# A change to a kernel

A Trainium2 kernel in Tile for eight cores. Each change is traced through the code before it is run; then its result is given, and at the end why.

## The inputs

From the reference program:

~~~python
kernel_name = 'mk_adaln_d1_jaxref_r8_64adff'
~~~

The reference program's inputs, by name, type and shape, before any split over the cores:

~~~text
L0_attn_x: bfloat16 [4, 512, 256]
L0_attn_B: bfloat16 [128, 256]
L0_attn_C: bfloat16 [256, 128]
L0_attn_D: bfloat16 [256]
L0_ffn_gate_w: bfloat16 [8, 256]
L0_ffn_w1: bfloat16 [8, 512, 256]
L0_ffn_w2: bfloat16 [8, 256, 512]
L0_ffn_w3: bfloat16 [8, 512, 256]
L0_c: bfloat16 [4, 256]
L0_wmod: bfloat16 [256, 1536]
~~~

## The kernel

This version passes the check below.

~~~python
from contextlib import ExitStack
from concourse import mybir
import concourse.bass as bass
from concourse.libnrt import PhysicalAddress, get_dma_mask_from_physical, logical_to_physical_core_id
ACT = mybir.ActivationFunctionType
ALU = mybir.AluOpType
AX = mybir.AxisListType
ENG = mybir.EngineType
BF = mybir.dt.bfloat16
F32 = mybir.dt.float32
U32 = mybir.dt.uint32
I32 = mybir.dt.int32
CAP = 96
ORDER = """
gE P0_0 P0_1 G0a P1_0 gA P1_1 P3_0 xe0aA G0b P3_1 xe0bA den xe0bD kp1 P2_1 P2_0 kp2 U1_1 G1 si_1 xe0aD most U1_0
rden U3_0 kp3 xe1D gS kp4 xe1A G2 sm si_0 U1_2 xe2D U1_3 xe2A gt ac_0 si_3 cw gM si_2 id0 G3 id1 U3_2 U3_1 xe3D ac_1
ac_2 PT_6 xe3A pt_6 U1_4 PT_1 PT_2 PT_0 U3_3 load ac_3 pt_1 pt_2 DN_1 si_4 cs_1 DN_2 cs_2 yb_1 U3_4 pt_0 C_1 PT_4
yb_2 C_2 ac_4 PT_3 pt_3 DN_3 pt_4 U1_6 cs_0 si_6 DN_0 cs_6 cs_3 yb_3 C_3 cs_4 DN_4 U1_5 yb_0 U3_5 yb_4 C_4 si_5 ac_5
PT_7 U1_7 PT_5 U3_6 pt_7 U3_7 si_7 pt_5 ac_6 cs_7 cs_5 DN_5 ac_7 DN_6 yb_5 DN_7 yb_6 C_5 C_0 yb_7 C_6 C_7
"""
GROUPS = [list(range(8))]
def input_shard_spec():
    return {
        "L0_attn_x": (("core_a", "core_b"), "hbm", None),
        "L0_c": (("core_a", "core_b"), None),
    }
def route(arm):
    rank = arm.logical % 8
    base = arm.logical - rank
    phys = [logical_to_physical_core_id(base + r, arm.node_id_4, trn_type="TRN2") for r in range(8)]
    assert phys[rank] == arm.pa.phys, (arm, phys)
    masks = [get_dma_mask_from_physical(p, phys[0]) for p in phys]
    total = sum(bin(m).count("1") for m in masks)
    to0 = PhysicalAddress.from_phys(phys[0], node_id=arm.node_id_4)
    return rank, to0, masks[rank], total
def kernel(tc, ins, outs):
    nc = tc.nc
    x, c = ins["L0_attn_x"], ins["L0_c"]
    Bw, Cw, Dw = ins["L0_attn_B"], ins["L0_attn_C"], ins["L0_attn_D"]
    gw, wmod = ins["L0_ffn_gate_w"], ins["L0_wmod"]
    w1, w2, w3 = ins["L0_ffn_w1"], ins["L0_ffn_w2"], ins["L0_ffn_w3"]
    out = outs[0]
    PE, DVE, SC, POOL, SP = nc.tensor, nc.vector, nc.scalar, nc.gpsimd, nc.sync
    with ExitStack() as es:
        sb = es.enter_context(tc.sbuf_pool(name="sb", bufs=1))
        wk = es.enter_context(tc.sbuf_pool(name="wk", bufs=8))
        ov = es.enter_context(tc.sbuf_pool(name="ov", bufs=2))
        pg = es.enter_context(tc.psum_pool(name="pg", bufs=3))
        pb = es.enter_context(tc.psum_pool(name="pb", bufs=4))
        po = es.enter_context(tc.psum_pool(name="po", bufs=1))
        es.enter_context(tc.manual_schedule())
        def tile(shape, dt, name):
            return sb.tile(shape, dt, name=name)
        def gbank(shape, dt, name):
            return pg.tile(shape, dt, name=name, tag="g")
        def bbank(shape, dt, name):
            return pb.tile(shape, dt, name=name, tag="b")
        def obank(shape, dt, name):
            return po.tile(shape, dt, name=name, tag="o")
        xs = tile([128, 2, 256], BF, "xs")
        cr = tile([2, 128], BF, "cr")
        wa = tile([128, 2, 768], BF, "wa")
        wb = tile([128, 2, 512], BF, "wb")
        gbw = tile([128, 2, 256], BF, "gbw")
        Bn = tile([128, 256], BF, "Bn")
        Cn = tile([128, 2, 128], BF, "Cn")
        gn = tile([9, 256], BF, "gn")
        W1 = [tile([128, 2, 2560], BF, "W1_0"), tile([128, 2, 1536], BF, "W1_1")]
        W3 = [tile([128, 2, 2560], BF, "W3_0"), tile([128, 2, 1536], BF, "W3_1")]
        W2 = [tile([128, 4, 1280], BF, "W2_0"), tile([128, 4, 512], BF, "W2_1"), tile([128, 4, 256], BF, "W2_2")]
        def place(W, firsts, e):
            n = max(m for m, f in enumerate(firsts) if f <= e)
            return W[n], e - firsts[n]
        def up_w(W, e, hb, j):
            w, k = place(W, (0, 5), e)
            return w[:, hb, k * 512 + j * 128:k * 512 + (j + 1) * 128]
        def down_w(e, j):
            w, k = place(W2, (0, 5, 7), e)
            return w[:, j, k * 256:(k + 1) * 256]
        wmv = wmod[:, :].rearrange("(k p) n -> p k n", p=128)
        w1f = w1[:, :, :].rearrange("e i h -> (e i) h")
        w3f = w3[:, :, :].rearrange("e i h -> (e i) h")
        w2f = w2[:, :, :].rearrange("e h i -> (e h) i")
        warm = tile([128, 512], BF, "warm")
        dummy = tile([128, 1], BF, "dummy")
        DVE.memset(warm[:], 0.0)
        SC.activation(dummy[:], warm[:, 0:1], ACT.Silu)
        SP.dma_start(out=xs[:], in_=x[0].rearrange("(t p) d -> p t d", p=128))
        SP.dma_start(out=wa[:, 0], in_=wmv[:, 0, 0:768])
        SP.dma_start(out=cr[:], in_=c[0].rearrange("(k p) -> k p", p=128))
        SP.dma_start(out=wa[:, 1], in_=wmv[:, 1, 0:768])
        SP.dma_start(out=Bn[:], in_=Bw[:, :])
        SP.dma_start(out=wb[:], in_=wmv[:, :, 768:1280])
        SP.dma_start(out=Cn[:], in_=Cw[:, :].rearrange("(p k) n -> p k n", k=2))
        SP.dma_start_transpose(out=W1[0][:], in_=w1f[0:2560, :])
        SP.dma_start_transpose(out=W3[0][:], in_=w3f[0:2560, :])
        SP.dma_start_transpose(out=W2[0][:], in_=w2f[0:1280, :])
        SP.dma_start_transpose(out=W1[1][:], in_=w1f[2560:4096, :])
        SP.dma_start_transpose(out=W3[1][:], in_=w3f[2560:4096, :])
        SP.dma_start_transpose(out=W2[1][:], in_=w2f[1280:1792, :])
        SP.dma_start_transpose(out=W2[2][:], in_=w2f[1792:2048, :])
        wps = gbank([128, 512], F32, "wps")
        def fill(n, w=512):
            for _ in range(n):
                PE.matmul(wps[:, 0:w], warm[:, 0:128], warm[:, 0:w], start=True, stop=True)
        mhalf = tile([128, 2], F32, "mhalf")
        idf = tile([128, 128], F32, "idf")
        idb = tile([128, 128], BF, "idb")
        ones = tile([128, 128], BF, "ones")
        tri = tile([128, 128], BF, "tri")
        iot = tile([128, 8], F32, "iot")
        kx = tile([128, 2, 2, 8], F32, "kx")
        iob = tile([128, CAP], F32, "iob")
        POOL.memset(mhalf[:], -0.5)
        POOL.memset(idf[:], 0.0)
        POOL.affine_select(out=idf[:], in_=idf[:], compare_op=ALU.not_equal, fill=1.0,
                           base=0, pattern=[[-1, 128]], channel_multiplier=1)
        POOL.tensor_copy(idb[:], idf[:])
        POOL.dma_start(out=gn[0:8, :], in_=gw[:, :])
        POOL.dma_start(out=gn[8:9, :], in_=Dw[:].unsqueeze(0))
        POOL.memset(ones[:], 1.0)
        sc = tile([128, 2], BF, "sc")
        cps = bbank([128, 2], BF, "cps")
        fill(6)
        PE.transpose(cps[:], cr[:], idb[0:2, 0:2])
        SC.activation(sc[:], cps[:], ACT.Silu)
        fill(1)
        st1 = tile([128, 2, 6], F32, "st1")
        mv1 = tile([128, 2, 2], F32, "mv1")
        ve1 = tile([128, 2], F32, "ve1")
        rs1 = tile([128, 2], F32, "rs1")
        xn = tile([128, 2, 256], F32, "xn")
        mod = tile([128, 4, 2], F32, "mod")
        mod2 = tile([128, 2, 2], F32, "mod2")
        scb = tile([128, 2, 128], BF, "scb")
        gab = tile([128, 2, 2], F32, "gab")
        ca1 = tile([128, 2], F32, "ca1")
        gas = tile([128, 2, 2], F32, "gas")
        ga = tile([128, 2, 2], F32, "ga")
        gad = tile([128, 2], F32, "gad")
        for t in range(2):
            DVE.bn_stats(st1[:, t], xs[:, t])
        for t in range(2):
            DVE.bn_aggr(mv1[:, t], st1[:, t])
        DVE.tensor_scalar(ve1[:], mv1[:, :, 1], 1e-5, None, op0=ALU.add)
        POOL.tensor_tensor(rs1[:], ve1[:], mhalf[:], ALU.pow)
        POOL.affine_select(out=tri[:], in_=ones[:], compare_op=ALU.is_gt, fill=0.0,
                           base=0, pattern=[[1, 128]], channel_multiplier=-1)
        POOL.affine_select(out=tri[:], in_=tri[:], compare_op=ALU.not_equal, fill=-256.0,
                           base=0, pattern=[[-1, 128]], channel_multiplier=1)
        def modcols(w, cols):
            mps = bbank([128, len(cols)], F32, "mps")
            for n, col in enumerate(cols):
                for kb in range(2):
                    PE.matmul(mps[:, n:n + 1], w[:, kb, col], sc[:, kb:kb + 1], start=(kb == 0), stop=(kb == 1))
            return mps
        def block(j):
            return slice(j * 128, (j + 1) * 128)
        def xnorm(t):
            DVE.tensor_scalar(xn[:, t], xs[:, t], mv1[:, t, 0:1], rs1[:, t:t + 1],
                              op0=ALU.subtract, op1=ALU.mult)
        mpsA = modcols(wa, [block(n) for n in range(6)] + [slice(512 + k, 767 + k, 2) for k in range(2)])
        SC.activation(mod[:].rearrange("p a b -> p (a b)"), mpsA[:], ACT.Copy)
        SC.activation(gab[:].rearrange("p a b -> p (a b)"), mpsA[:, 4:8], ACT.Abs, scale=2.0)
        bt_ps = bbank([128, 256], BF, "bt_ps")
        for hb in range(2):
            PE.transpose(bt_ps[:, hb * 128:(hb + 1) * 128], Bn[:, hb * 128:(hb + 1) * 128], idb[:])
        BT = tile([128, 2, 128], F32, "BT")
        SC.activation(BT[:].rearrange("p a b -> p (a b)"), bt_ps[:], ACT.Copy)
        fill(1)
        xnorm(0)
        xnorm(1)
        DVE.tensor_scalar(ca1[:], mod[:, 1], 1.0, None, op0=ALU.add)
        DVE.tensor_scalar(gas[:], mod[:, 2:4], 0.0, 0.5, op0=ALU.is_ge, op1=ALU.subtract)
        DVE.scalar_tensor_tensor(ga[:], gab[:], 0.5, gas[:], op0=ALU.max, op1=ALU.mult)
        g_ps = bbank([128, 2, 10], BF, "g_ps")
        for hb in range(2):
            PE.transpose(g_ps[:, hb, 0:9], gn[:, hb * 128:(hb + 1) * 128], idb[0:9, 0:9])
        xT_ps = [gbank([128, 2, 128], F32, "xT_ps") for _ in range(2)]
        for t in range(2):
            for hb in range(2):
                PE.transpose(xT_ps[t][:, hb], xn[:, t, hb * 128:(hb + 1) * 128], idf[:])
        Cg = tile([128, 2, 128], BF, "Cg")
        dg = tile([128, 2, 128], F32, "dg")
        DVE.tensor_scalar(Cg[:, 0], Cn[:, 0], ga[:, 1, 0:1], None, op0=ALU.mult)
        POOL.tensor_scalar(Cg[:, 1], Cn[:, 1], ga[:, 1, 1:2], None, op0=ALU.mult)
        with nc.allow_non_contiguous_dma(reason="a block of columns"):
            POOL.dma_start(out=gbw[:], in_=wmv[:, :, 1280:1536])
        POOL.tensor_copy(scb[:], sc[:].unsqueeze(2).to_broadcast([128, 2, 128]))
        idg = [tile([128, 136], BF, f"idg{t}") for t in range(2)]
        for t in range(2):
            POOL.tensor_copy(idg[t][:, 0:128], idb[:])
        POOL.memset(kx[:], 1.0)
        POOL.iota(iot[:], pattern=[[1, 8]], base=0, channel_multiplier=0,
                  allow_small_or_imprecise_dtypes=True)
        POOL.iota(iob[:], pattern=[[1, CAP]], base=-256, channel_multiplier=0,
                  allow_small_or_imprecise_dtypes=True)
        gT = tile([128, 2, 9], F32, "gT")
        DVE.tensor_copy(gT[:], g_ps[:, :, 0:9])
        DVE.tensor_tensor(gad[:], ga[:, 0], gT[:, :, 8], ALU.mult)
        hT = tile([128, 2, 256], F32, "hT")
        for t in range(2):
            tok = slice(t * 128, (t + 1) * 128)
            if t == 1:
                for hb in range(2):
                    DVE.tensor_scalar(hT[:, hb, tok], xT_ps[t][:, hb], ca1[:, hb:hb + 1], mod[:, 0, hb:hb + 1],
                                      op0=ALU.mult, op1=ALU.add)
            else:
                for hb in range(2):
                    SC.activation(hT[:, hb, tok], xT_ps[t][:, hb], ACT.Identity, bias=mod[:, 0, hb:hb + 1],
                                  scale=ca1[:, hb:hb + 1])
        for hb in range(2):
            DVE.tensor_scalar(dg[:, hb], idb[:], gad[:, hb:hb + 1], None, op0=ALU.mult)
        mpsB = modcols(wb, [block(n) for n in range(4)])
        SC.activation(mod2[:].rearrange("p a b -> p (a b)"), mpsB[:], ACT.Copy)
        ct_ps = bbank([128, 256], F32, "ct_ps")
        for k in range(2):
            PE.matmul(ct_ps[:, k::2], Cg[:, k], idb[:], start=True, stop=True)
        CT = tile([128, 256], F32, "CT")
        DVE.tensor_copy(CT[:], ct_ps[:])
        stT = tile([128, 256], F32, "stT")
        for t in range(2):
            tok = slice(t * 128, (t + 1) * 128)
            st_ps = gbank([128, 128], F32, "st_ps")
            for hb in range(2):
                PE.matmul(st_ps[:], BT[:, hb], hT[:, hb, tok], start=(hb == 0), stop=(hb == 1))
            SC.activation(stT[:, tok], st_ps[:], ACT.Tanh)
        x1 = tile([128, 2, 256], F32, "x1")
        x1T = tile([128, 2, 256], F32, "x1T")
        st2 = tile([128, 2, 6], F32, "st2")
        mv2 = tile([128, 2, 2], F32, "mv2")
        ve2 = tile([128, 2], F32, "ve2")
        rs2 = tile([128, 2], F32, "rs2")
        at = [[bbank([128, 128], F32, "at") for _ in range(2)] for _ in range(2)]
        def atD(t):
            for hb in range(2):
                PE.matmul(at[t][hb][:], hT[:, hb, t * 128:(t + 1) * 128], dg[:, hb], start=True, stop=False)
        def atS(t, hb):
            PE.matmul(at[t][hb][:], stT[:, t * 128:(t + 1) * 128], CT[:, hb * 128:(hb + 1) * 128],
                      start=False, stop=True)
            DVE.tensor_tensor(x1[:, t, hb * 128:(hb + 1) * 128], at[t][hb][:],
                              xs[:, t, hb * 128:(hb + 1) * 128], ALU.add)
        def x1trans(t):
            x2 = gbank([128, 2, 128], F32, "x2")
            for hb in range(2):
                PE.transpose(x2[:, hb], x1[:, t, hb * 128:(hb + 1) * 128], idf[:])
            SC.activation(x1T[:, :, t * 128:(t + 1) * 128], x2[:], ACT.Copy)
        cb1 = tile([128, 2], F32, "cb1")
        gcs = tile([128, 2, 2, 8], F32, "gcs")
        gch = tile([128, 2, 2, 8], BF, "gch")
        gcl = tile([128, 2, 2, 8], BF, "gcl")
        gf = tile([128, 2, 8], F32, "gf")
        lb0 = tile([128, 8], F32, "lb0")
        DVE.tensor_scalar(cb1[:], mod2[:, 1], 1.0, None, op0=ALU.add)
        DVE.tensor_tensor(gcs[:, 1], gT[:, :, 0:8], mod2[:, 0].unsqueeze(2).to_broadcast([128, 2, 8]), ALU.mult)
        DVE.tensor_tensor(gcs[:, 0], gT[:, :, 0:8], cb1[:].unsqueeze(2).to_broadcast([128, 2, 8]), ALU.mult)
        DVE.tensor_copy(gch[:], gcs[:])
        DVE.tensor_tensor(gcl[:], gcs[:], gch[:], ALU.subtract)
        atD(0)
        mg_ps = obank([128, 2, 8], F32, "mg_ps")
        for hb in range(2):
            PE.matmul(mg_ps[:], ones[:], gch[:, :, hb], start=(hb == 0), stop=False)
        for hb in range(2):
            PE.matmul(mg_ps[:], ones[:], gcl[:, :, hb], start=False, stop=(hb == 1))
        DVE.scalar_tensor_tensor(gf[:], mg_ps[:, 0:1].to_broadcast([128, 2, 8]), -1.0 / 256, gcs[:, 0],
                                 op0=ALU.mult, op1=ALU.add)
        atS(0, 0)
        atS(0, 1)
        DVE.bn_stats(st2[:, 0], x1[:, 0])
        atD(1)
        atS(1, 0)
        atS(1, 1)
        DVE.bn_stats(st2[:, 1], x1[:, 1])
        x1trans(0)
        x1trans(1)
        DVE.bn_aggr(mv2[:, 0], st2[:, 0])
        DVE.tensor_copy(lb0[:], mg_ps[:, 1])
        DVE.bn_aggr(mv2[:, 1], st2[:, 1])
        DVE.tensor_scalar(ve2[:], mv2[:, :, 1], 1e-5, None, op0=ALU.add)
        POOL.tensor_tensor(rs2[:], ve2[:], mhalf[:], ALU.pow)
        lr = bbank([128, 2, 8], F32, "lr")
        for t in range(2):
            for hb in range(2):
                PE.matmul(lr[:, t], x1T[:, hb, t * 128:(t + 1) * 128], gf[:, hb],
                          start=(hb == 0), stop=(hb == 1))
        oacc = obank([128, 512], F32, "oacc")
        PE.matmul(oacc[:], idf[:], x1[:].rearrange("p t d -> p (t d)"), start=True, stop=False)
        sh = [128, 2, 2, 8]
        lg = tile([128, 2, 8], F32, "lg")
        m8 = tile([128, 2, 8], F32, "m8")
        i8 = tile([128, 2, 8], U32, "i8")
        nmr = tile([128, 2], F32, "nmr")
        xn2b = tile([128, 2, 256], BF, "xn2b")
        oh = tile(sh, BF, "oh")
        la = tile([128, 2, 8], F32, "la")
        dd = tile(sh, F32, "dd")
        ff = tile(sh, F32, "ff")
        kp = tile(sh, F32, "kp")
        dm = tile(sh, F32, "dm")
        th = tile(sh, F32, "th")
        den = tile(sh, F32, "den")
        sm = tile([128, 2, 2], F32, "sm")
        gt = tile([128, 2, 2], F32, "gt")
        cw = tile(sh, F32, "cw")
        f2 = lambda a: a[:].rearrange("p a b e -> p (a b e)")
        mb = m8[:, :, 0:2].unsqueeze(3).to_broadcast(sh)
        lb = lg[:].unsqueeze(2).to_broadcast(sh)
        for t in range(2):
            DVE.scalar_tensor_tensor(lg[:, t], lr[:, t], rs2[:, t:t + 1], lb0[:], op0=ALU.mult, op1=ALU.add)
        SC.activation(la[:], lg[:], ACT.Abs)
        for t in range(2):
            DVE.max(m8[:, t], lg[:, t])
        DVE.scalar_tensor_tensor(nmr[:], mv2[:, :, 0], -1.0, rs2[:], op0=ALU.mult, op1=ALU.mult)
        for t in range(2):
            SC.activation(xn2b[:, t], x1[:, t], ACT.Identity, bias=nmr[:, t:t + 1], scale=rs2[:, t:t + 1])
        for t in range(2):
            DVE.max_index(i8[:, t], m8[:, t], lg[:, t])
        DVE.tensor_tensor(dd[:], lb, mb, ALU.subtract)
        DVE.tensor_tensor(oh[:], iot[:].unsqueeze(1).unsqueeze(1).to_broadcast(sh),
                          i8[:, :, 0:2].unsqueeze(3).to_broadcast(sh), ALU.is_equal)
        pos = bbank([128, 2, 8], F32, "pos")
        for k in range(2):
            PE.matmul(pos[:, 0], tri[:], oh[:, 0, k], start=(k == 0), stop=(k == 1))
        for k in range(2):
            PE.matmul(pos[:, 1], ones[:], oh[:, 0, k], start=(k == 0), stop=False)
        for k in range(2):
            PE.matmul(pos[:, 1], tri[:], oh[:, 1, k], start=False, stop=(k == 1))
        DVE.tensor_scalar(f2(dm), f2(dd), 0.0, None, op0=ALU.min)
        SC.activation(f2(th), f2(dm), ACT.Tanh, scale=0.5)
        DVE.tensor_tensor(ff[:], la[:].unsqueeze(2).to_broadcast(sh), mb, ALU.max)
        DVE.tensor_scalar(kx[:, :, 1], oh[:, :, 0], -1.0, 1.0, op0=ALU.mult, op1=ALU.add)
        cnt_ps = bbank([128, 8], F32, "cnt_ps")
        for n in range(4):
            PE.matmul(cnt_ps[:], ones[:], oh[:, n // 2, n % 2], start=(n == 0), stop=(n == 3))
        P = [tile([128, 2, 2, CAP], BF, f"P{q}") for q in range(4)]
        posf = tile([128, 2, 8], F32, "posf")
        DVE.tensor_copy(posf[:], pos[:])
        def onehot(eng, e, t):
            eng.tensor_scalar(P[e // 2][:, t, e % 2], iob[:], posf[:, t, e:e + 1], None, op0=ALU.is_equal)
        for e in range(4, 8):
            for t in range(2):
                onehot(POOL, e, t)
        xe = [tile([128, 2, 2 * CAP], BF, f"xe{q}") for q in range(4)]
        most = tile([128, 1], I32, "most")
        gba = tile([128, 256], F32, "gba")
        gbs = tile([128, 256], F32, "gbs")
        gb = tile([128, 256], F32, "gb")
        xg, pt, cs, sg, hg, yg, pe1, pe3, pTp, yps, misc = ({} for _ in range(11))
        def gather(q, e0=0, e1=2):
            c0, c1 = e0 * CAP, e1 * CAP
            if e0 == 0:
                xg[q] = [gbank([128, 2 * CAP], F32, "xg") for _ in range(2)]
            for hb in range(2):
                for t in range(2):
                    PE.matmul(xg[q][hb][:, c0:c1], xn2b[:, t, hb * 128:(hb + 1) * 128],
                              P[q][:, t, e0:e1].rearrange("p e c -> p (e c)"), start=(t == 0), stop=(t == 1))
        def xe_act(q, e0=0, e1=2):
            c = slice(e0 * CAP, e1 * CAP)
            SC.activation(xe[q][:, 1, c], xg[q][1][:, c], ACT.Identity, bias=mod2[:, 0, 1:2], scale=cb1[:, 1:2])
        def xe_dve(q, e0=0, e1=2):
            c = slice(e0 * CAP, e1 * CAP)
            DVE.tensor_scalar(xe[q][:, 0, c], xg[q][0][:, c], cb1[:, 0:1], mod2[:, 0, 0:1],
                              op0=ALU.mult, op1=ALU.add)
        def half(e, W):
            p = bbank([128, 4 * CAP], F32, "p")
            for j in range(4):
                for hb in range(2):
                    PE.matmul(p[:, j * CAP:(j + 1) * CAP], up_w(W, e, hb, j),
                              xe[e // 2][:, hb, (e % 2) * CAP:(e % 2 + 1) * CAP],
                              start=(hb == 0), stop=(hb == 1))
            return p
        def up1(e):
            pe1[e] = half(e, W1)
        def silu(e):
            sg[e] = wk.tile([128, 4 * CAP], BF, name="s", tag="s")
            SC.activation(sg[e][:], pe1[e][:], ACT.Silu)
        def up3(e):
            pe3[e] = half(e, W3)
        def act(e):
            hg[e] = wk.tile([128, 4 * CAP], BF, name="h", tag="h")
            DVE.tensor_tensor(hg[e][:], sg[e][:], pe3[e][:], ALU.mult)
        def ptrans(e):
            pTp[e] = gbank([CAP, 2, 136], F32, "pT")
            for t in range(2):
                PE.matmul(pTp[e][:, t], P[e // 2][:, t, e % 2], idg[t][:], start=True, stop=True)
        def ptcopy(e):
            pt[e] = wk.tile([CAP, 2, 136], BF, name="pt", tag="pt")
            SC.activation(pt[e][:], pTp[e][:], ACT.Copy)
        def slotgate(e):
            cs[e] = wk.tile([CAP, 1], F32, name="cs", tag="cs")
            DVE.tensor_tensor(cs[e][:], pt[e][:, 0, 128 + e:129 + e], pt[e][:, 1, 128 + e:129 + e], ALU.add)
        def down(e):
            yps[e] = gbank([CAP, 256], F32, "ye")
            for j in range(4):
                PE.matmul(yps[e][:], hg[e][:, j * CAP:(j + 1) * CAP], down_w(e, j), start=(j == 0), stop=(j == 3))
        def yscale(e):
            yg[e] = wk.tile([CAP, 256], BF, name="yb", tag="yb")
            DVE.scalar_tensor_tensor(yg[e][:], yps[e][:], cs[e][:], gb[0:CAP], op0=ALU.mult, op1=ALU.mult)
        last = [w for w in ORDER.split() if w[:2] == "C_"][-1]
        def combine(e):
            for t in range(2):
                PE.matmul(oacc[:, t * 256:(t + 1) * 256], pt[e][:, t, 0:128], yg[e][:],
                          start=False, stop=(last == f"C_{e}" and t == 1))
        def gate_rows():
            misc["gb"] = bbank([128, 256], F32, "gbps")
            for kb in range(2):
                PE.matmul(misc["gb"][:], scb[:, kb], gbw[:, kb], start=(kb == 0), stop=(kb == 1))
        def load_most():
            misc["full"] = nc.values_load(
                most[0:1, 0:1], engines=[ENG.PE, ENG.DVE, ENG.Activation], min_val=0, max_val=256,
                skip_runtime_bounds_check_because="it counts some of 256 tokens")
        steps = {
            "most": lambda: DVE.tensor_reduce(most[:], cnt_ps[:], axis=AX.X, op=ALU.max),
            "load": load_most,
            "G0a": lambda: gather(0, 0, 1), "G0b": lambda: gather(0, 1, 2),
            "xe0aA": lambda: xe_act(0, 0, 1), "xe0bA": lambda: xe_act(0, 1, 2),
            "xe0aD": lambda: xe_dve(0, 0, 1), "xe0bD": lambda: xe_dve(0, 1, 2),
            "gE": gate_rows,
            "gA": lambda: SC.activation(gba[:], misc["gb"][:], ACT.Abs, scale=2.0),
            "gS": lambda: DVE.tensor_scalar(gbs[:], misc["gb"][:], 0.0, 0.5, op0=ALU.is_ge, op1=ALU.subtract),
            "gM": lambda: DVE.scalar_tensor_tensor(gb[:], gba[:], 0.5, gbs[:], op0=ALU.max, op1=ALU.mult),
            "kp1": lambda: DVE.scalar_tensor_tensor(f2(kp), f2(ff), -0.02, f2(dd), op0=ALU.mult, op1=ALU.is_le),
            "den": lambda: DVE.tensor_scalar(f2(den), f2(th), -1.0, 1.0, op0=ALU.mult, op1=ALU.add),
            "kp2": lambda: DVE.tensor_tensor(f2(kp), f2(kp), f2(kx), ALU.mult),
            "rden": lambda: DVE.reciprocal(f2(den), f2(den)),
            "kp3": lambda: DVE.scalar_tensor_tensor(f2(kp), f2(th), 1.0, f2(kp), op0=ALU.add, op1=ALU.mult),
            "kp4": lambda: DVE.tensor_tensor(f2(kp), f2(kp), f2(den), ALU.mult),
            "sm": lambda: DVE.tensor_reduce(sm[:], kp[:], axis=AX.X, op=ALU.add),
            "gt": lambda: DVE.reciprocal(gt[:], sm[:]),
            "cw": lambda: DVE.tensor_tensor(cw[:], oh[:], gt[:].unsqueeze(3).to_broadcast(sh), ALU.mult),
            "id0": lambda: DVE.tensor_tensor(idg[0][:, 128:136], cw[:, 0, 0], cw[:, 0, 1], ALU.add),
            "id1": lambda: DVE.tensor_tensor(idg[1][:, 128:136], cw[:, 1, 0], cw[:, 1, 1], ALU.add),
        }
        for q in range(1, 4):
            steps[f"G{q}"] = lambda q=q: gather(q)
            steps[f"xe{q}A"] = lambda q=q: xe_act(q)
            steps[f"xe{q}D"] = lambda q=q: xe_dve(q)
        for e in range(8):
            for key, step in (("U1", up1), ("si", silu), ("U3", up3), ("ac", act), ("PT", ptrans), ("pt", ptcopy),
                              ("cs", slotgate), ("DN", down), ("yb", yscale), ("C", combine)):
                steps[f"{key}_{e}"] = lambda step=step, e=e: step(e)
            for t in range(2):
                steps[f"P{e}_{t}"] = lambda e=e, t=t: onehot(DVE, e, t)
        for w in ORDER.split():
            steps[w]()
        full = misc["full"]
        fin = [tile([128, 256], BF, f"fin{t}") for t in range(2)]
        for t in range(2):
            SC.activation(fin[t][:], oacc[:, t * 256:(t + 1) * 256], ACT.Copy)
        with tc.If(full > CAP):
            xo = tile([128, 2, 256], BF, "xo")
            for hb in range(2):
                xp = gbank([128, 256], BF, "xp")
                for t in range(2):
                    PE.transpose(xp[:, t * 128:(t + 1) * 128], xn2b[:, t, hb * 128:(hb + 1) * 128], idb[:])
                DVE.tensor_scalar(xo[:, hb], xp[:], cb1[:, hb:hb + 1], mod2[:, 0, hb:hb + 1],
                                  op0=ALU.mult, op1=ALU.add)
            zd = tile([128, 2, 256], F32, "zd")
            combf = tile([128, 2, 8], F32, "combf")
            DVE.memset(zd[:], 0.0)
            for t in range(2):
                DVE.tensor_copy(combf[:, t], idg[t][:, 128:136])
            for e in range(8):
                ha = []
                for j0 in (0, 2):
                    pd = []
                    for W in (W1, W3):
                        p = bbank([128, 2, 256], F32, "pd")
                        for j in range(2):
                            for hb in range(2):
                                PE.matmul(p[:, j], up_w(W, e, hb, j0 + j), xo[:, hb],
                                          start=(hb == 0), stop=(hb == 1))
                        pd.append(p)
                    sd = ov.tile([128, 2, 256], BF, name="sd", tag="sd")
                    SC.activation(sd[:], pd[0][:], ACT.Silu)
                    hd = ov.tile([128, 2, 256], BF, name="hd", tag="hd")
                    DVE.tensor_tensor(hd[:], sd[:], pd[1][:], ALU.mult)
                    ha.append(hd)
                for t in range(2):
                    yd = gbank([128, 256], F32, "yd")
                    for j in range(4):
                        PE.matmul(yd[:], ha[j // 2][:, j % 2, t * 128:(t + 1) * 128],
                                  down_w(e, j), start=(j == 0), stop=(j == 3))
                    DVE.scalar_tensor_tensor(zd[:, t], yd[:], combf[:, t, e:e + 1], zd[:, t],
                                             op0=ALU.mult, op1=ALU.add)
            for t in range(2):
                DVE.tensor_tensor(zd[:, t], zd[:, t], gb[:], ALU.mult)
                DVE.tensor_tensor(fin[t][:], zd[:, t], x1[:, t], ALU.add)
        every = [tile([128, 8, 256], BF, f"every{t}") for t in range(2)]
        ov = out[:, :, :].rearrange("b s d -> (b s) d").rearrange("(r t p) d -> t p r d", r=8, t=2)
        with tc.collective(replica_groups=GROUPS, shared_outs=[ev[:] for ev in every], sems=2) as cc:
            for arm in tc.SwitchCoreId([ENG.Pool, ENG.SP]):
                rank, to0, mask, total = route(arm)
                for t in range(2):
                    cc.remote_dma(every[t][:, rank], fin[t][:], remote_sem=cc.sems[t],
                                  pid=to0.pnc, routing_id=to0.rid, dma_engine_mask=mask)
                if rank == 0:
                    for t in range(2):
                        cc.wait_inc(cc.sems[t], total, acquire=[every[t][:]])
                        SP.dma_start(out=ov[t], in_=every[t][:])
~~~

## The check

Each version is built for the chip and then run in the instruction-level simulator with its race detector on. The run must end, and the outputs must be finite and agree with the reference within bounds. A version can fail by a data race, a semaphore race, a deadlock, NaN or inf, wrong values, a read of memory that it has not written, or a refusal by the build. The simulator fills memory that was never written with NaN and refuses most reads of bytes that still belong to an earlier tile. Tile gives a tile its slot at its first write; tiles of one tag take their slots in the order in which the code first writes them, while other ready work may be reordered; a deadlock over slots is found when the kernel is built. The race detector takes semaphore waits and drains, with what follows from them, as order. Queue order serves between TensorE's matmuls and transposes, except in the row-tile case below; on another engine it does not order a compute instruction's write after an earlier compute instruction's read, whatever the distance. It also counts as data races, when nothing orders them, two engines on one PSUM bank and 32-partition quadrant, reads included; two matmuls from different row tiles of one tiling mode into one bank and quadrant; and two Pool instructions in which different Q7 cores both read or both write the same 16 partitions, the cores being counted from each operand's start partition. A wait on an engine's compute instruction covers its earlier compute instructions. Most reads of SBUF or PSUM bytes last written under another tensor's name are refused, padding included.

## Change 1, to the kernel above

~~~diff
--- before.py
+++ after.py
@@ -12,11 +12,12 @@
 I32 = mybir.dt.int32
 CAP = 96
 ORDER = """
-gE P0_0 P0_1 G0a P1_0 gA P1_1 P3_0 xe0aA G0b P3_1 xe0bA den xe0bD kp1 P2_1 P2_0 kp2 U1_1 G1 si_1 xe0aD most U1_0
-rden U3_0 kp3 xe1D gS kp4 xe1A G2 sm si_0 U1_2 xe2D U1_3 xe2A gt ac_0 si_3 cw gM si_2 id0 G3 id1 U3_2 U3_1 xe3D ac_1
-ac_2 PT_6 xe3A pt_6 U1_4 PT_1 PT_2 PT_0 U3_3 load ac_3 pt_1 pt_2 DN_1 si_4 cs_1 DN_2 cs_2 yb_1 U3_4 pt_0 C_1 PT_4
-yb_2 C_2 ac_4 PT_3 pt_3 DN_3 pt_4 U1_6 cs_0 si_6 DN_0 cs_6 cs_3 yb_3 C_3 cs_4 DN_4 U1_5 yb_0 U3_5 yb_4 C_4 si_5 ac_5
-PT_7 U1_7 PT_5 U3_6 pt_7 U3_7 si_7 pt_5 ac_6 cs_7 cs_5 DN_5 ac_7 DN_6 yb_5 DN_7 yb_6 C_5 C_0 yb_7 C_6 C_7
+posf P5_0 P0_0 P0_1 P1_0 P4_1 G0a most P1_1 P2_1 xe0aD P2_0 G0b xe0aA P3_1 gE P6_1 P3_0 U1_0 G1 xe0bA ff xe0bD kp1
+den xe1D U1_1 kp2 gA xe1A P5_1 U3_1 gS P6_0 si_0 si_1 P4_0 U1_3 kp3 G2 rden xe2A kp4 xe2D P7_0 sm U1_2 ac_1 si_3
+si_2 gt P7_1 U3_3 load cw id0 id1 G3 U1_4 xe3D U3_2 gM xe3A ac_3 PT_2 pt_2 PT_0 PT_5 pt_5 cs_2 U3_0 PT_3 pt_0 U3_4
+pt_3 ac_0 cs_5 cs_0 PT_1 pt_1 PT_6 cs_3 pt_6 DN_1 DN_0 ac_2 cs_1 yb_1 si_4 DN_3 yb_0 C_1 C_0 cs_6 PT_4 yb_3 U1_5 C_3
+ac_4 pt_4 si_5 DN_4 U1_6 cs_4 U1_7 yb_4 C_4 U3_6 PT_7 U3_5 DN_2 si_6 U3_7 ac_6 si_7 ac_5 DN_5 pt_7 cs_7 yb_2 ac_7
+yb_5 DN_6 yb_6 DN_7 C_2 yb_7 C_6 C_5 C_7
 """
 GROUPS = [list(range(8))]
 def input_shard_spec():
@@ -230,6 +231,8 @@
         st2 = tile([128, 2, 6], F32, "st2")
         mv2 = tile([128, 2, 2], F32, "mv2")
         ve2 = tile([128, 2], F32, "ve2")
+        nm2 = tile([128, 2], F32, "nm2")
+        nmr = tile([128, 2], F32, "nmr")
         rs2 = tile([128, 2], F32, "rs2")
         at = [[bbank([128, 128], F32, "at") for _ in range(2)] for _ in range(2)]
         def atD(t):
@@ -277,7 +280,9 @@
         DVE.tensor_copy(lb0[:], mg_ps[:, 1])
         DVE.bn_aggr(mv2[:, 1], st2[:, 1])
         DVE.tensor_scalar(ve2[:], mv2[:, :, 1], 1e-5, None, op0=ALU.add)
+        DVE.tensor_scalar(nm2[:], mv2[:, :, 0], -1.0, None, op0=ALU.mult)
         POOL.tensor_tensor(rs2[:], ve2[:], mhalf[:], ALU.pow)
+        POOL.tensor_tensor(nmr[:], nm2[:], rs2[:], ALU.mult)
         lr = bbank([128, 2, 8], F32, "lr")
         for t in range(2):
             for hb in range(2):
@@ -289,7 +294,6 @@
         lg = tile([128, 2, 8], F32, "lg")
         m8 = tile([128, 2, 8], F32, "m8")
         i8 = tile([128, 2, 8], U32, "i8")
-        nmr = tile([128, 2], F32, "nmr")
         xn2b = tile([128, 2, 256], BF, "xn2b")
         oh = tile(sh, BF, "oh")
         la = tile([128, 2, 8], F32, "la")
@@ -307,17 +311,16 @@
         lb = lg[:].unsqueeze(2).to_broadcast(sh)
         for t in range(2):
             DVE.scalar_tensor_tensor(lg[:, t], lr[:, t], rs2[:, t:t + 1], lb0[:], op0=ALU.mult, op1=ALU.add)
+        for t in range(2):
+            SC.activation(xn2b[:, t], x1[:, t], ACT.Identity, bias=nmr[:, t:t + 1], scale=rs2[:, t:t + 1])
         SC.activation(la[:], lg[:], ACT.Abs)
         for t in range(2):
             DVE.max(m8[:, t], lg[:, t])
-        DVE.scalar_tensor_tensor(nmr[:], mv2[:, :, 0], -1.0, rs2[:], op0=ALU.mult, op1=ALU.mult)
-        for t in range(2):
-            SC.activation(xn2b[:, t], x1[:, t], ACT.Identity, bias=nmr[:, t:t + 1], scale=rs2[:, t:t + 1])
         for t in range(2):
             DVE.max_index(i8[:, t], m8[:, t], lg[:, t])
-        DVE.tensor_tensor(dd[:], lb, mb, ALU.subtract)
         DVE.tensor_tensor(oh[:], iot[:].unsqueeze(1).unsqueeze(1).to_broadcast(sh),
                           i8[:, :, 0:2].unsqueeze(3).to_broadcast(sh), ALU.is_equal)
+        DVE.tensor_tensor(dd[:], lb, mb, ALU.subtract)
         pos = bbank([128, 2, 8], F32, "pos")
         for k in range(2):
             PE.matmul(pos[:, 0], tri[:], oh[:, 0, k], start=(k == 0), stop=(k == 1))
@@ -327,19 +330,15 @@
             PE.matmul(pos[:, 1], tri[:], oh[:, 1, k], start=False, stop=(k == 1))
         DVE.tensor_scalar(f2(dm), f2(dd), 0.0, None, op0=ALU.min)
         SC.activation(f2(th), f2(dm), ACT.Tanh, scale=0.5)
-        DVE.tensor_tensor(ff[:], la[:].unsqueeze(2).to_broadcast(sh), mb, ALU.max)
         DVE.tensor_scalar(kx[:, :, 1], oh[:, :, 0], -1.0, 1.0, op0=ALU.mult, op1=ALU.add)
         cnt_ps = bbank([128, 8], F32, "cnt_ps")
         for n in range(4):
             PE.matmul(cnt_ps[:], ones[:], oh[:, n // 2, n % 2], start=(n == 0), stop=(n == 3))
         P = [tile([128, 2, 2, CAP], BF, f"P{q}") for q in range(4)]
         posf = tile([128, 2, 8], F32, "posf")
-        DVE.tensor_copy(posf[:], pos[:])
         def onehot(eng, e, t):
-            eng.tensor_scalar(P[e // 2][:, t, e % 2], iob[:], posf[:, t, e:e + 1], None, op0=ALU.is_equal)
-        for e in range(4, 8):
-            for t in range(2):
-                onehot(POOL, e, t)
+            at = pos if e == 0 else posf
+            eng.tensor_scalar(P[e // 2][:, t, e % 2], iob[:], at[:, t, e:e + 1], None, op0=ALU.is_equal)
         xe = [tile([128, 2, 2 * CAP], BF, f"xe{q}") for q in range(4)]
         most = tile([128, 1], I32, "most")
         gba = tile([128, 256], F32, "gba")
@@ -349,17 +348,19 @@
         def gather(q, e0=0, e1=2):
             c0, c1 = e0 * CAP, e1 * CAP
             if e0 == 0:
-                xg[q] = [gbank([128, 2 * CAP], F32, "xg") for _ in range(2)]
+                xg[q, e0] = [gbank([128, 2 * CAP], F32, "xg") for _ in range(2)]
+            else:
+                xg[q, e0] = [bbank([128, 2 * CAP], F32, "xg") for _ in range(2)]
             for hb in range(2):
                 for t in range(2):
-                    PE.matmul(xg[q][hb][:, c0:c1], xn2b[:, t, hb * 128:(hb + 1) * 128],
+                    PE.matmul(xg[q, e0][hb][:, c0:c1], xn2b[:, t, hb * 128:(hb + 1) * 128],
                               P[q][:, t, e0:e1].rearrange("p e c -> p (e c)"), start=(t == 0), stop=(t == 1))
         def xe_act(q, e0=0, e1=2):
             c = slice(e0 * CAP, e1 * CAP)
-            SC.activation(xe[q][:, 1, c], xg[q][1][:, c], ACT.Identity, bias=mod2[:, 0, 1:2], scale=cb1[:, 1:2])
+            SC.activation(xe[q][:, 1, c], xg[q, e0][1][:, c], ACT.Identity, bias=mod2[:, 0, 1:2], scale=cb1[:, 1:2])
         def xe_dve(q, e0=0, e1=2):
             c = slice(e0 * CAP, e1 * CAP)
-            DVE.tensor_scalar(xe[q][:, 0, c], xg[q][0][:, c], cb1[:, 0:1], mod2[:, 0, 0:1],
+            DVE.tensor_scalar(xe[q][:, 0, c], xg[q, e0][0][:, c], cb1[:, 0:1], mod2[:, 0, 0:1],
                               op0=ALU.mult, op1=ALU.add)
         def half(e, W):
             p = bbank([128, 4 * CAP], F32, "p")
@@ -402,7 +403,7 @@
                 PE.matmul(oacc[:, t * 256:(t + 1) * 256], pt[e][:, t, 0:128], yg[e][:],
                           start=False, stop=(last == f"C_{e}" and t == 1))
         def gate_rows():
-            misc["gb"] = bbank([128, 256], F32, "gbps")
+            misc["gb"] = gbank([128, 256], F32, "gbps")
             for kb in range(2):
                 PE.matmul(misc["gb"][:], scb[:, kb], gbw[:, kb], start=(kb == 0), stop=(kb == 1))
         def load_most():
@@ -410,6 +411,8 @@
                 most[0:1, 0:1], engines=[ENG.PE, ENG.DVE, ENG.Activation], min_val=0, max_val=256,
                 skip_runtime_bounds_check_because="it counts some of 256 tokens")
         steps = {
+            "posf": lambda: DVE.tensor_copy(posf[:], pos[:]),
+            "ff": lambda: DVE.tensor_tensor(ff[:], la[:].unsqueeze(2).to_broadcast(sh), mb, ALU.max),
             "most": lambda: DVE.tensor_reduce(most[:], cnt_ps[:], axis=AX.X, op=ALU.max),
             "load": load_most,
             "G0a": lambda: gather(0, 0, 1), "G0b": lambda: gather(0, 1, 2),
@@ -440,7 +443,7 @@
                               ("cs", slotgate), ("DN", down), ("yb", yscale), ("C", combine)):
                 steps[f"{key}_{e}"] = lambda step=step, e=e: step(e)
             for t in range(2):
-                steps[f"P{e}_{t}"] = lambda e=e, t=t: onehot(DVE, e, t)
+                steps[f"P{e}_{t}"] = lambda e=e, t=t: onehot(DVE if e < 4 else POOL, e, t)
         for w in ORDER.split():
             steps[w]()
         full = misc["full"]
~~~

### Trace

1. The diff, hunk by hunk.
 - `ORDER` is rewritten. It moves the first writes of tags `g` (3 banks), `b` (4 banks) and the `wk` tags, and adds words `posf` and `ff`.
 - `nm2` (new) and `nmr` (moved up) are `[128, 2]` F32 tiles.
 - DVE writes `nm2`; POOL writes `nmr` after `rs2`.
 - The later `nmr` tile and its DVE write are removed.
 - The `xn2b` activations move before `la`; `dd` moves after `oh`.
 - `ff` and `posf` become steps. The POOL loop over experts 4 to 7 becomes steps, and `onehot` reads `pos` for expert 0.
 - `gather` keys `xg` by `(q, e0)`, and `G0b` takes two `b` banks. `xe_act` and `xe_dve` follow.
 - `gbps` moves from tag `b` to tag `g`.

2. `nm2` and `nmr`. `DVE.tensor_scalar(nm2[:], mv2[:, :, 0], -1.0, ...)` follows both `bn_aggr` calls, so both columns of `mv2` are written. `POOL.tensor_tensor(nmr[:], nm2[:], rs2[:], ALU.mult)` has SBUF F32 operands only, so POOL never touches PSUM. Its neighbour is the `rs2` power on the same engine. Could different Q7 cores collide? Every operand starts at partition 0, so core k serves the same 16 partitions in both, and the read of `rs2` is a dependency for which Tile generates the semaphore. The value is still -mean times rs.

3. `xn2b` reads `bias=nmr[:, t:t + 1]` under the moved name, now written earlier in the text. `la` still follows `lg`. `oh` reads `iot` and `i8`; `dd` reads `lg` and `m8`, and is written before `dm` reads it. No reader precedes its writer here.

4. `onehot`. The local `at = pos if e == 0 else posf` shadows the outer `at` only inside the function. For e = 0 the instruction takes `iob` from SBUF and a `[P, 1]` fp32 scalar from PSUM. Is the PSUM scalar legal? The Trainium skill limits VectorE to one PSUM tensor input and says pointer scalars do not count; here there is no PSUM tensor input at all. POOL is used only for `e >= 4`, and those read `posf` in SBUF. `pos` columns 0 to 7 are written for both t by the `tri` and `ones` matmuls. `posf` is the first word, so P5_0 and P1_0 follow its write.

5. Are all words present and in order? The sixteen `P` words occur once each: 5_0, 0_0, 0_1, 1_0, 4_1, 1_1, 2_1, 2_0, 3_1, 6_1, 3_0, 5_1, 6_0, 4_0, 7_0, 7_1. G0a follows P0_0 and P0_1. G0b follows P1_1. G1 comes after P3_0, the last of experts 2 and 3. G2 comes after P4_0 and P5_1. G3 comes after P7_1. `ff` precedes `kp1`. The gate runs kp1, den, kp2, kp3, rden, kp4, sm, gt, cw, id0, id1: `kp3` does not use `den`, and `kp4` reads it after the reciprocal. `gA` and `gS` precede `gM`, which precedes the first `yb_1`. `most` precedes `load`.

6. Split gather. `G0a` writes columns 0:96 of `xg[0, 0]`; `xe0aD` and `xe0aA` read 0:96 there. `G0b` writes 96:192 of `xg[0, 1]`; `xe0bA` and `xe0bD` pass e0=1 and read 96:192. For q >= 1, e0 defaults to 0 in all three functions and columns 0:192 are written. Does a read fall on the unwritten half? Columns 96:192 of `xg[0, 0]` and 0:96 of `xg[0, 1]` have no reader. Separate banks also keep the second group's start flag away from the first group.

7. Tag `g`, three slots, walked as strict rotation, which is harder than picking any free slot.
 - xg0a takes two and gbps the third.
 - G1 reuses xg0a's pair, read by xe0aD and xe0aA before G1.
 - G2 reuses gbps (gA and gS are before G2) and xg1's first (xe1D).
 - G3 reuses xg1's second (xe1A) and xg2's first (xe2D). PT_2 takes xg2's second (xe2A).
 - PT_0 and PT_5 need xe3D and xe3A, both earlier. PT_3 needs pt_2, PT_1 needs pt_0, PT_6 needs pt_5.
 - DN_1 needs pt_3, DN_0 pt_1, DN_3 pt_6, PT_4 yb_1, DN_4 yb_0, PT_7 yb_3.
 - DN_2 needs pt_4, DN_5 yb_4, DN_6 pt_7, DN_7 yb_2.
 Each release is earlier in the order.

8. Tag `b`, four slots. Ten tiles precede `lr`; then come pos and cnt_ps.
 - G0b reuses the slots of at[1][1] and lr, both read before ORDER starts.
 - U1_0 reuses pos (posf, P0_0, P0_1 done) and U1_1 reuses cnt_ps (most done).
 - U3_1 needs xe0bD and U1_3 needs xe0bA.
 - U1_2 needs si_0, U3_3 si_1, U1_4 ac_1, U3_2 si_3, U3_0 si_2, U3_4 ac_3.
 - U1_5 needs si_4, U1_6 ac_2, U1_7 ac_0, U3_6 ac_4, U3_5 si_5, U3_7 si_6.
 One tight point is U3_5, when p1_6, p1_7 and p3_6 are live; one slot remains, and si_6 comes before U3_7. So a slot deadlock would need a release later in the text, and there is none.

9. Expert chains. All eight experts have U1, si, U3, ac, PT, pt, cs, DN, yb and C. Checked at both ends: expert 1 runs cs_1, yb_1, C_1 after DN_1 and pt_1; expert 2 runs ac_2, DN_2, yb_2, C_2; expert 7 runs ac_7, DN_7, yb_7, C_7. PT_2 is first and follows id1, so all 136 columns of `idg` exist. `last` evaluates to `C_7`, which is the final combine issued, so the stop flag stays on the last matmul. Each `wk` tag holds 8 slots for 8 tiles.

10. PSUM engines. `pos` is read by DVE alone. `gbps` is read by ACT (`gA`) and DVE (`gS`), whose same-tensor same-bank accesses Tile orders. xg halves for DVE and ACT are separate tiles, hence separate banks. Banks total 3 + 4 + 1 = 8, as before.

11. After ORDER, the overflow branch takes `g` and `b` tiles only once all earlier ones have had their last access earlier in the text. The output path is untouched, and SBUF growth is one 8-byte-wide tile.

12. Weighing. No fault was met. The riskiest new access is the `b` bank pair of G0b next to `pos` and `cnt_ps`; the order `posf ... P0_1 ... most ... G0b ... U1_0` closes it, with xe0bA and xe0bD before U3_1 and U1_3. The PSUM scalar read is next and is legal. The forecast is that this version passes.

Verdict before the run: it passes the check (chance of passing: 90 in 100).

### Result

The version passed the check.

## Why change 1 passed

A near version read memory that it had not written, or went out of bounds:

~~~text
concourse.bass_interp.WorkerFailure: Worker process crashed during simulation: 1 (exit code 1), 2 (exit code 1), 3 (exit code 1), 4 (exit code 1), 5 (exit code 1), 6 (exit code 1), 7 (exit code 1), 8 (exit code 1)
Worker 1 raised RuntimeError: Attempt to read data for psum tensor xg_421 (id: 26) accessed memory that's potentially conflicting with
- at_293 (line 58, id: 12)
- lr_343 (line 58, id: 19)
~~~

From that version to this one:

~~~diff
--- before.py
+++ after.py
@@ -13,5 +13,5 @@
 CAP = 96
 ORDER = """
-posf P5_0 P0_0 P0_1 P1_0 P4_1 G0a P1_1 P2_1 xe0aD P2_0 G0b xe0aA P3_1 gE P6_1 P3_0 U1_0 G1 xe0bA ff xe0bD most kp1
+posf P5_0 P0_0 P0_1 P1_0 P4_1 G0a most P1_1 P2_1 xe0aD P2_0 G0b xe0aA P3_1 gE P6_1 P3_0 U1_0 G1 xe0bA ff xe0bD kp1
 den xe1D U1_1 kp2 gA xe1A P5_1 U3_1 gS P6_0 si_0 si_1 P4_0 U1_3 kp3 G2 rden xe2A kp4 xe2D P7_0 sm U1_2 ac_1 si_3
 si_2 gt P7_1 U3_3 load cw id0 id1 G3 U1_4 xe3D U3_2 gM xe3A ac_3 PT_2 pt_2 PT_0 PT_5 pt_5 cs_2 U3_0 PT_3 pt_0 U3_4
@@ -349,17 +349,17 @@
             c0, c1 = e0 * CAP, e1 * CAP
             if e0 == 0:
-                xg[q] = [gbank([128, 2 * CAP], F32, "xg") for _ in range(2)]
+                xg[q, e0] = [gbank([128, 2 * CAP], F32, "xg") for _ in range(2)]
             else:
-                xg[q] = [bbank([128, 2 * CAP], F32, "xg") for _ in range(2)]
+                xg[q, e0] = [bbank([128, 2 * CAP], F32, "xg") for _ in range(2)]
             for hb in range(2):
                 for t in range(2):
-                    PE.matmul(xg[q][hb][:, c0:c1], xn2b[:, t, hb * 128:(hb + 1) * 128],
+                    PE.matmul(xg[q, e0][hb][:, c0:c1], xn2b[:, t, hb * 128:(hb + 1) * 128],
                               P[q][:, t, e0:e1].rearrange("p e c -> p (e c)"), start=(t == 0), stop=(t == 1))
         def xe_act(q, e0=0, e1=2):
             c = slice(e0 * CAP, e1 * CAP)
-            SC.activation(xe[q][:, 1, c], xg[q][1][:, c], ACT.Identity, bias=mod2[:, 0, 1:2], scale=cb1[:, 1:2])
+            SC.activation(xe[q][:, 1, c], xg[q, e0][1][:, c], ACT.Identity, bias=mod2[:, 0, 1:2], scale=cb1[:, 1:2])
         def xe_dve(q, e0=0, e1=2):
             c = slice(e0 * CAP, e1 * CAP)
-            DVE.tensor_scalar(xe[q][:, 0, c], xg[q][0][:, c], cb1[:, 0:1], mod2[:, 0, 0:1],
+            DVE.tensor_scalar(xe[q][:, 0, c], xg[q, e0][0][:, c], cb1[:, 0:1], mod2[:, 0, 0:1],
                               op0=ALU.mult, op1=ALU.add)
         def half(e, W):
~~~

The easiest place to break was the split gather. `ORDER` has `G0a ... xe0aD P2_0 G0b xe0aA`, so `xe0aA` reads the first half only after `G0b` has allocated its own pair.

The line that keeps this right is `xg[q, e0] = [bbank([128, 2 * CAP], F32, "xg") for _ in range(2)]`, together with the read `xg[q, e0][1][:, c]`. `xe_act(0, 0, 1)` looks up `xg[0, 0]`, whose columns 0:96 `G0a` wrote. `xe_act(0, 1, 2)` looks up `xg[0, 1]`, whose columns 96:192 `G0b` wrote.

The near version bound both pairs to `xg[q]`. Its `G0b` replaced the first pair, so `xe0aA` read columns 0:96 of the new hb=1 bank, where only 96:192 had been written. `xe0aD` stands before `G0b` and was safe.

The message fits: it refuses a read of an `xg` tile over bytes of `at_293` and `lr_343`. Counting tag `b` in rotation over four slots, `at[0][0]` is the 7th tile, `lr` the 11th and `G0b`'s hb=1 tile the 15th, all in one slot. The message names no instruction, but the reader is `xe0aA`: in the near version no other read of an `xg` tile meets columns that were not written.

The rule is the check's: most reads of bytes last written under another tensor's name are refused, and this one was. The near version also had `most` later, still ahead of `U1_1`, the next user of that slot in rotation.

The trace in hindsight. The forecast was right. Step 6 decided it: it matched each half's reads to the columns written under the same key. It did not remark that `xe0aA` follows `G0b`, the order that makes the key necessary. Step 12 then named the slots beside `pos` and `cnt_ps` as the riskiest access, not this lookup. The rotations in steps 7 and 8 recount correctly, and `G0b` does reuse the slots of `at[1][1]` and `lr`. The result settles step 4's doubt about the PSUM pointer scalar only for the build and simulator; a chip was not run.

To carry over. When a split of one step allocates a second tile under a shared dictionary entry, check in the issue order whether any reader of the first tile comes after the second allocation, and which key that reader looks up.
